# A change to a kernel

A Trainium2 kernel in raw Bass. Each change is traced through the code before it is run; then its result is given, and at the end why.

## The inputs

The reference program's inputs, by name, type and shape:

~~~text
L0_attn_hidden_states: float32 [1, 2048, 512]
L0_attn_w_qkv: float32 [1536, 512]
L0_attn_b_qkv: float32 [1536]
L0_ffn_gate_w: float32 [16, 512]
L0_ffn_sgate_w: float32 [1, 512]
L0_ffn_w13: float32 [16, 704, 512]
L0_ffn_w2: float32 [16, 512, 352]
L0_ffn_shared_gate_up_w: float32 [2816, 512]
L0_ffn_shared_down_w: float32 [512, 1408]
L0_c: float32 [1, 512]
L0_wmod: float32 [512, 3072]
~~~

## The kernel

This version passes the check below. Parts that the changes do not touch are left out, as marked.

~~~python
import numpy as np
import concourse.bass as bass
from concourse import mybir
from concourse.alu_op_type import AluOpType as ALU
from contextlib import ExitStack
F32 = mybir.dt.float32
F32R = mybir.dt.float32r
BF16 = mybir.dt.bfloat16
I32 = mybir.dt.int32
U32 = mybir.dt.uint32
ACT = mybir.ActivationFunctionType
X = mybir.AxisListType.X
P = 128
TOKENS = 2048
DIM = 512
HEADS = 16
HEAD = DIM // HEADS
KC = DIM // P
TT = TOKENS // P
EXPERTS = 16
TOP = 4
# ... lines 22 to 24 left out
MASKED = -1e30
def staged(eng, n, stages, period=2, peeled=0):
    leads = [lead for _, lead in stages]
    start, end = peeled - min(leads), n - max(leads)
    end -= (end - start) % period
    def step(s):
        for stage, lead in stages:
            if 0 <= s + lead < n:
                stage(s + lead, (s + lead) % period)
    for s in range(-max(leads), start):
        step(s)
    with eng.Fori(0, (end - start) // period) as i:
        for u in range(period):
            for stage, lead in stages:
                stage(period * i + (start + u + lead), (start + u + lead) % period)
    for s in range(end, n - min(leads)):
        step(s)
def settle(eng, settled):
    eng.sem_inc(settled, 1)
def tile_of(ap, t):
    if isinstance(t, int):
        return ap[:, t]
    return ap[:, bass.ds(t, 1)].squeeze(1)
def rows_of(dram, t, rows=P):
    return dram[bass.ds(t * rows, rows), :]
def norm_and_project(nc, persist, x, w_qkv_t, b_qkv, rope, c, w_mod_t):
    ctx = ExitStack()
    with ctx:
        def sb(name, shape, dt=F32):
            return ctx.enter_context(nc.sbuf_tensor(name, shape, dt))
        def sem(name):
            return ctx.enter_context(nc.semaphore(name))
# ... lines 57 to 62 left out
        c_rows = sb("c_rows", [P, KC, P])
        x_sb = sb("x_sb", [P, 2, DIM])
# ... lines 65 to 71 left out
        qk_cos = sb("qk_cos", [P, 2, 2 * DIM])
        qk_sin = sb("qk_sin", [P, 2 * DIM])
# ... lines 74 to 79 stand in the diff
        R, V = persist.R, persist.V
        sgn, mag = qk_sin[:, 0:DIM], qk_sin[:, DIM:2 * DIM]
# ... lines 82 to 84 left out
        w_mod = [flat_R[:, j * KC * DIM:(j + 1) * KC * DIM] for j in range(4)]
# ... lines 86 to 90 left out
        x_loaded = [sem(f"x_loaded{i}") for i in range(2)]
# ... lines 92 to 94 left out
        mod_ready = sem("mod_ready")
        w_hi_ready = sem("w_hi_ready")
        w_lo_ready = sem("w_lo_ready")
# ... lines 98 to 109 left out
        vec_step = sem("vec_step")
# ... lines 111 to 116 stand in the diff
        ident_ready = sem("ident_ready")
        block = ctx.enter_context(nc.Block())
        @block.sync
        def _(sync):
            sync.dma_start(cvec[:, 0, :], c).then_inc(c_loaded, 16)
            def load_mod(j):
                sync.dma_start(w_mod[j], w_mod_t[:, j].rearrange("p k n -> p (k n)")).then_inc(wmod_loaded[j], 16)
# ... lines 124 to 136 stand in the diff
            load_x(2, 0)
# ... lines 138 to 145 left out
        def _(pool):
            nc.gpsimd.memset(ident[:], 0.0).then_inc(ident_step, 1)
# ... lines 148 to 153 stand in the diff
                pool.wait_ge(xn_ready, t + 1)
                nc.gpsimd.tensor_tensor(h[:, u], h[:, u], mod[1], ALU.mult).then_inc(h_scaled, 1)
# ... lines 156 to 166 left out
        def _(act):
            act.wait_ge(c_loaded, 16)
# ... lines 169 to 189 stand in the diff
            vec.wait_ge(c_exp, 1)
            nc.vector.tensor_scalar(cvec[:, 2], cvec[:, 1], 1.0, None, ALU.add).then_inc(vec_step, 1)
# ... lines 192 to 260 left out
        @block.tensor
        def _(pe):
# ... lines 263 to 284 stand in the diff
                    for k in range(KC):
                        ks = slice(k * P, (k + 1) * P)
                        ns = slice(n * DIM, (n + 1) * DIM)
                        for m, (a, b) in enumerate(((hT_lo, w_hi), (hT_hi, w_lo), (hT_hi, w_hi))):
# ... lines 289 to 322 stand in the diff
        if n in late:
            events.append(("O", late[n]))
        if n:
            events.append(("A", blocks[n - 1]))
# ... lines 327 to 360 stand in the diff
    with ctx:
        def sb(name, shape, dt=F32):
            return ctx.enter_context(nc.sbuf_tensor(name, shape, dt))
        def psum(name, shape):
            return ctx.enter_context(nc.psum_tensor(name, shape, F32))
# ... lines 366 to 392 stand in the diff
        x_taken = sem("x_taken")
# ... lines 394 to 399 left out
        p_used = sem("p_used")
# ... lines 401 to 462 stand in the diff
            def handle(eng, kind, q, u, e, ahead):
                if kind == "T":
# ... lines 465 to 468 left out
                elif kind == "S":
# ... lines 470 to 472 left out
                    nc.scalar.activation(probs[b][:, :, e["skip"]:], ps_s[b][:, :, e["skip"]:], ACT.Exp,
                                         scale=HEAD ** -0.5).then_inc(p_ready, 1)
# ... lines 475 to 492 stand in the diff
                    eng.wait_ge(m_ready, m + 1)
# ... lines 494 to 500 stand in the diff
                    eng.wait_ge(max_step, head * 2 + 1)
                    nc.vector.tensor_scalar(neg_max[:, 0], row_max[:], -1.0, None, ALU.mult).then_inc(max_step, 1)
# ... lines 503 to 512 stand in the diff
                    o = ps_x[:, 0:SLICE * 2 * (HEAD + 1)].rearrange("p (j h f) -> p j h f", h=2, f=HEAD + 1)
                    nc.vector.reciprocal(o_inv[:], o[:, :, :, HEAD:]).then_inc(inv_ready, 1)
# ... lines 515 to 519 left out
        @block.tensor
        def _(pe):
# ... lines 522 to 529 stand in the diff
                if kind == "T":
                    if e["g"] == 0 and e["kind"] == 0:
# ... lines 532 to 550 stand in the diff
                    eng.wait_ge(neg_ready, q * 2 + (e["hh"] + 1))
                    nc.tensor.transpose(ps_x[0:32, 0:P], neg_max[:].rearrange("p a t -> p (a t)").bitcast(F32),
                                        ident[:]).then_inc(x_ready, 1)
# ... lines 554 to 559 stand in the diff
                    qs = slice(e["s"] * DIM + skip, (e["s"] + 1) * DIM)
                    diagonal = e["kt"] >= SLICE * e["s"]
                    for hh in range(2):
# ... lines 563 to 569 stand in the diff
                    b, n, skip = e["b"] % 2, q * BLOCKS + e["b"], e["skip"]
                    eng.wait_ge(p_ready, n + (1 + CREDITS))
# ... lines 572 to 591 left out
def norm_and_route(nc, persist, x, gates_t):
    ctx = ExitStack()
    with ctx:
        def sb(name, shape, dt=F32):
            return ctx.enter_context(nc.sbuf_tensor(name, shape, dt))
        def sem(name):
            return ctx.enter_context(nc.semaphore(name))
        R, ident = persist.R, persist.ident
        h2T_hi, h2T_lo = persist.wide_hi, persist.wide_lo
        mod = sb("mod2", [P, 3, DIM])
# ... lines 602 to 605 left out
        x1 = sb("x1", [P, 2, DIM])
# ... lines 607 to 622 left out
        picked = sb("picked", [P, TT, TOP, EXPERTS])
# ... lines 624 to 632 left out
        slot_number = sb("slot_number", [P, TT, TOP])
# ... lines 634 to 637 left out
        tile_iota = sb("tile_iota", [P, SLOT_TILES, 1])
# ... lines 639 to 647 stand in the diff
        ps_g = ctx.enter_context(nc.psum_tensor("ps_g", [P, TT, LOGITS], F32))
# ... lines 649 to 651 left out
        x_loaded = [sem(f"x_in_loaded{i}") for i in range(2)]
# ... lines 653 to 671 left out
        exps_ready = sem("exps_ready")
# ... lines 673 to 684 stand in the diff
            sync.dma_start(mod[:], persist.mod_dram[:, 0:3]).then_inc(consts_loaded, 16)
# ... lines 686 to 701 left out
        def _(pool):
# ... lines 703 to 706 left out
            nc.gpsimd.iota(expert_iota[:], [[1, EXPERTS]], base=0, channel_multiplier=0,
                           allow_small_or_imprecise_dtypes=True).then_inc(const_ready, 1)
            nc.gpsimd.iota(full_iota[:], [[SLOTS, MOST]], base=0, channel_multiplier=0,
# ... lines 710 to 716 stand in the diff
            nc.gpsimd.affine_select(out=earlier_tok[:], in_=earlier_tok[:], compare_op=ALU.is_gt, fill=0.0, base=0,
                                    pattern=[[1, P]], channel_multiplier=-1).then_inc(const_ready, 1)
# ... lines 719 to 721 left out
            def modulate(t, u):
                pool.wait_ge(xn_ready, t + 1)
                nc.gpsimd.tensor_tensor(h2[:, u], h2[:, u], mod[:, 2], ALU.mult).then_inc(h2_scaled, 1)
                pool.wait_ge(h2_scaled, t + 1)
# ... lines 726 to 747 stand in the diff
            nc.scalar.activation(gate_hi[:], gate_raw[:], ACT.Copy).then_inc(gate_hi_ready, 1)
            def std(t, u):
# ... lines 750 to 767 left out
        def _(vec):
# ... lines 769 to 799 left out
            def then(instruction):
                steps[0] += 1
                instruction.then_inc(route_step, 1)
                vec.wait_ge(route_step, steps[0])
# ... lines 804 to 835 left out
            then(nc.vector.tensor_tensor(end_tile[:, 0], first_tile[:], n_tiles[:, 0], ALU.add))
            then(nc.vector.tensor_scalar(first_slot[:, 0], first_tile[:], float(SLOTS), None, ALU.mult))
# ... lines 838 to 844 stand in the diff
            then(nc.vector.tensor_scalar(tile_number[:], tile_number[:], float(EXPERTS - 1), None, ALU.min))
            then(nc.vector.tensor_copy(persist.tile_expert[:], tile_number[:]))
# ... lines 847 to 878 left out
CHUNKS = SHARED // P
SPANS = TOKENS // DIM
def shared_expert(nc, persist, w_shared_t):
    GU = KC * 2 * P
    ctx = ExitStack()
    with ctx:
        def sb(name, shape, dt=F32):
            return ctx.enter_context(nc.sbuf_tensor(name, shape, dt))
        def sem(name):
            return ctx.enter_context(nc.semaphore(name))
        h2T_hi, h2T_lo, total = persist.wide_hi, persist.wide_lo, persist.shared_sum
# ... lines 890 to 894 left out
        a_hi = [sb(f"sh_a_hi{i}", [P, DIM], F32R) for i in range(2)]
# ... lines 896 to 901 stand in the diff
        zeroed = sem("sh_zeroed")
# ... lines 903 to 909 left out
        block = ctx.enter_context(nc.Block())
        N = CHUNKS * SPANS
# ... lines 912 to 915 left out
        def _(sync):
            for j in range(2):
                sync.dma_start(raw[j][:], w_shared_t[j]).then_inc(loaded[j], 16)
            def load(j, u):
                sync.wait_ge(w_hi_ready, j - 1)
                sync.wait_ge(w_lo_ready, j - 1)
                sync.dma_start(raw[u][:], w_shared_t[bass.ds(j, 1)].rearrange("o p n -> p (o n)")).then_inc(loaded[u], 16)
            with sync.Fori(0, (CHUNKS - 2) // 2) as i:
# ... lines 924 to 929 stand in the diff
                act.wait_ge(loaded[u], 16 * (j // 2 + 1) if isinstance(j, int) else (j - u) * 8 + 16)
# ... lines 931 to 1001 left out
        def sb(name, shape, dt=F32):
            return ctx.enter_context(nc.sbuf_tensor(name, shape, dt))
        def sem(name):
            return ctx.enter_context(nc.semaphore(name))
        ident = persist.ident
# ... lines 1007 to 1025 left out
        ps_x = ctx.enter_context(nc.psum_tensor("ex_ps_x", [P, KC, SLOTS], F32))
# ... lines 1027 to 1050 left out
        block = ctx.enter_context(nc.Block())
        N = SLOT_TILES
        def arrivals(t, u, each=16):
# ... lines 1054 to 1075 left out
        def _(pool):
            pool.wait_ge(table_ready, 1)
            def gather(t, u):
                if not (isinstance(t, int) and t < 2):
                    pool.wait_ge(x_turned, t - 1)
                nc.gpsimd.tensor_copy(now[u][:], slot_tok[:, 2 * t:2 * t + 2] if isinstance(t, int) else
                                      slot_tok[:, bass.ds(2 * t, 2)]).then_inc(now_ready, 1)
                pool.wait_ge(now_ready, t + 1)
                settle(pool, persist.settled)
                for c in range(2):
                    pool.indirect_dma_start(rows[u][:, c], None, persist.h2_dram,
                                            bass.IndirectOffsetOnAxis(ap=now[u][:, c:c + 1], axis=0)
                                            ).then_inc(gathered[u], 16)
            staged(pool, N, [(gather, 2)], peeled=2)
# ... lines 1090 to 1190 left out
def combine(nc, persist, out):
    ctx = ExitStack()
    with ctx:
        def sb(name, shape, dt=F32):
# ... lines 1195 to 1236 stand in the diff
                for j in range(TOP):
                    pool.indirect_dma_start(picked[u][:, j], None, persist.y_dram,
# ... lines 1239 to 1268 stand in the diff
    def kept(name, shape, dt=F32):
        return nc.dram_tensor(name, shape, dt, kind="Internal").ap()
    persist = Kept()
    persist.mod_dram = kept("mod_dram", [P, 4, DIM])
    persist.x1_dram = kept("x1_dram", [TOKENS, DIM])
    persist.h2_dram = kept("h2_dram", [TOKENS, DIM])
    persist.slot_token = kept("slot_token", [SLOT_TILES * SLOTS, 1], I32)
    persist.y_dram = kept("y_dram", [SLOT_TILES * SLOTS, DIM])
    with ExitStack() as whole:
        persist.settled = whole.enter_context(nc.semaphore("settled"))
        def sb(stack, name, shape, dt=F32):
            return stack.enter_context(nc.sbuf_tensor(name, shape, dt))
# ... lines 1281 to 1288 stand in the diff
            persist.R = sb(attending, "R", [P, TT, 2 * DIM])
# ... lines 1290 to 1294 left out
        persist.shared_sum = sb(whole, "shared_sum", [P, TT, DIM])
# ... lines 1296 to 1341 left out
~~~

## The check

Each version is built for the chip and then run in the instruction-level simulator with its race detector on. The run must end, and the outputs must be finite and agree with the reference within bounds. A version can fail by a data race, a semaphore race, a deadlock, NaN or inf, wrong values, a read of memory that it has not written, or a refusal by the build. The simulator fills memory that was never written with NaN and refuses most reads of bytes that still belong to an earlier tile. The race detector takes semaphore waits and drains, with what follows from them, as order. Queue order serves between TensorE's matmuls and transposes, except in the row-tile case below; on another engine it does not order a compute instruction's write after an earlier compute instruction's read, whatever the distance. It also counts as data races, when nothing orders them, two engines on one PSUM bank and 32-partition quadrant, reads included; two matmuls from different row tiles of one tiling mode into one bank and quadrant; and two Pool instructions in which different Q7 cores both read or both write the same 16 partitions, the cores being counted from each operand's start partition. A wait on an engine's compute instruction covers its earlier compute instructions. Most reads of SBUF or PSUM bytes last written under another tensor's name are refused, padding included.

## Change 1, to the kernel above

~~~diff
--- before.py
+++ after.py
@@ -74,6 +74,7 @@
         ps_t = [ctx.enter_context(nc.psum_tensor(f"ps_t{i}", [P, DIM], F32)) for i in range(2)]
         ps_qkv = [ctx.enter_context(nc.psum_tensor(f"ps_qkv{i}", [P, E3], F32)) for i in range(2)]
         first_mod = sb("first_mod", [P, 2, DIM])
+        ps_mod = [ps_qkv[j // 3][:, (j % 3) * DIM:(j % 3 + 1) * DIM] for j in range(6)]
         later = qk[:].rearrange("p u (j n) -> p (u j) n", n=DIM)
         mod = [first_mod[:, 0], first_mod[:, 1], later[:, 0], later[:, 1], later[:, 2], later[:, 3]]
         ident = persist.ident
@@ -111,6 +112,7 @@
         pool_step = sem("pool_step")
         h_scaled = sem("h_scaled")
         ident_step = sem("ident_step")
+        const_step = sem("const_step")
         gate_step = sem("gate_step")
         gates_ready = sem("gates_ready")
         mod_kept = sem("mod_kept")
@@ -124,13 +126,13 @@
             load_mod(0)
             load_mod(1)
             sync.dma_start(x_sb[:, 0], x[0:P, :]).then_inc(x_loaded[0], 16)
+            sync.dma_start(x_sb[:, 1], x[P:2 * P, :]).then_inc(x_loaded[1], 16)
             for k in range(KC):
                 sync.dma_start(w_raw[k], w_qkv_t[:, k]).then_inc(w_loaded[k], 16)
             sync.dma_start(bias[:], b_qkv.partition_broadcast(P)).then_inc(tables_loaded, 16)
             sync.dma_start(rope_sb[:], rope).then_inc(tables_loaded, 16)
             for j in range(2, 6):
                 load_mod(j)
-            sync.dma_start(x_sb[:, 1], x[P:2 * P, :]).then_inc(x_loaded[1], 16)
             def load_x(t, u):
                 sync.wait_ge(xn_ready, t - 1)
                 sync.dma_start(x_sb[:, u], rows_of(x, t)).then_inc(x_loaded[u], 16)
@@ -148,6 +150,20 @@
             pool.wait_ge(ident_step, 1)
             nc.gpsimd.affine_select(out=ident[:], in_=ident[:], compare_op=ALU.not_equal, fill=1.0, base=0,
                                     pattern=[[-1, P]], channel_multiplier=1).then_inc(ident_ready, 1)
+            ident_bf, mask, own_tile = persist.ident_bf, persist.mask, persist.own_tile
+            nc.gpsimd.memset(ident_bf[:], 0.0).then_inc(const_step, 1)
+            nc.gpsimd.memset(mask[:], 0.0).then_inc(const_step, 1)
+            nc.gpsimd.memset(own_tile[:], 0.0).then_inc(const_step, 1)
+            pool.wait_ge(const_step, 3)
+            nc.gpsimd.affine_select(out=ident_bf[:], in_=ident_bf[:], compare_op=ALU.not_equal, fill=1.0, base=0,
+                                    pattern=[[-1, P]], channel_multiplier=1)
+            nc.gpsimd.affine_select(out=mask[:], in_=mask[:], compare_op=ALU.is_ge, fill=MASKED, base=0,
+                                    pattern=[[-1, P]], channel_multiplier=1)
+            for part in range(2):
+                nc.gpsimd.affine_select(out=own_tile[:], in_=own_tile[:], compare_op=ALU.not_equal, fill=1.0,
+                                        base=-TT * part, pattern=[[-1, TT]],
+                                        channel_multiplier=1).then_inc(const_step, 1)
+                pool.wait_ge(const_step, 4 + part)
             pool.wait_ge(mod_ready, 2)
             pool.wait_ge(tables_loaded, 32)
             def modulate(t, u):
@@ -169,21 +185,22 @@
             nc.scalar.activation(cvec[:, 1], cvec[:, 0], ACT.Exp, scale=-1.0).then_inc(c_exp, 1)
             def evacuate_mod(j):
                 act.wait_ge(mod_summed, j + 1)
-                nc.scalar.activation(mod[j], ps_t[j % 2][:], ACT.Copy,
+                nc.scalar.activation(mod[j], ps_mod[j], ACT.Copy,
                                      bias=1.0 if j in (1, 4) else 0.0).then_inc(mod_ready, 1)
             for k in range(KC):
                 if k < 2:
                     evacuate_mod(k)
                 act.wait_ge(w_loaded[k], 16)
                 nc.scalar.activation(w_hi[:, k], w_raw[k], ACT.Copy).then_inc(w_hi_ready, 1)
-            for j in range(2, 6):
-                evacuate_mod(j)
             def std(t, u):
                 act.wait_ge(var_ready, t + 1)
                 nc.scalar.activation(small[:, 1:2], small[:, 0:1], ACT.Sqrt).then_inc(std_ready, 1)
             def split_hi(t, u):
                 act.wait_ge(hT_summed, t + 1)
                 nc.scalar.activation(hT_hi[:, u], ps_t[u][:], ACT.Copy).then_inc(hT_hi_ready, 1)
+                if isinstance(t, int) and t == 0:
+                    for j in range(2, 6):
+                        evacuate_mod(j)
             staged(act, TT, [(std, 2), (split_hi, 1)])
         @block.vector
         def _(vec):
@@ -263,22 +280,25 @@
             pe.wait_ge(c_ready, 1)
             def modulation(j):
                 pe.wait_ge(wmod_loaded[j], 16)
-                if j >= 2:
-                    pe.wait_ge(mod_ready, j - 1)
                 for k in range(KC):
-                    last = nc.tensor.matmul(ps_t[j % 2][:], c_rows[:, k], w_mod[j][:, k * DIM:(k + 1) * DIM],
+                    last = nc.tensor.matmul(ps_mod[j], c_rows[:, k], w_mod[j][:, k * DIM:(k + 1) * DIM],
                                             start=k == 0, stop=k == KC - 1)
                 last.then_inc(mod_summed, 1)
-            for j in range(6):
-                modulation(j)
+            modulation(0)
+            modulation(1)
             pe.wait_ge(ident_ready, 1)
-            pe.wait_ge(mod_ready, 6)
             def transpose_h(t, u):
                 pe.wait_ge(h_ready, t + 1)
                 for k in range(KC):
                     last = nc.tensor.transpose(ps_t[u][:, k * P:(k + 1) * P], h[:, u, k * P:(k + 1) * P], ident[:])
                 last.then_inc(hT_summed, 1)
+                if isinstance(t, int) and t == 0:
+                    for j in range(2, 6):
+                        modulation(j)
             def project(t, u):
+                if isinstance(t, int) and t == 0:
+                    pe.wait_ge(mod_ready, 6)
+                    pe.wait_ge(w_lo_ready, KC)
                 pe.wait_ge(hT_lo_ready, t + 1)
                 pe.wait_ge(qkv_read, t + 1)
                 for n in range(3):
@@ -289,34 +309,44 @@
                             last = nc.tensor.matmul(ps_qkv[u][:, ns], a[:, u, ks], b[:, k, ns],
                                                     start=k == 0 and m == 0, stop=k == KC - 1 and m == 2)
                 last.then_inc(qkv_summed, 1)
-            pe.wait_ge(w_lo_ready, KC)
             pe.sem_inc(qkv_read, 2)
             staged(pe, TT, [(transpose_h, 1), (project, 0)])
 PAIRS = HEADS // 2
+AHEAD = 1.06
+BEHIND_SLICE = 1.5
 SLICE = 4
 STACK = 3 * HEAD
 def prepare_events():
-    events, m = [], 0
-    for hh in range(2):
-        for g in range(TT // SLICE):
-            for kind in range(2):
-                events.append(("T", dict(hh=hh, kind=kind, g=g)))
-            for qt in range(SLICE * g, SLICE * g + SLICE):
-                end = (qt + 1) * P
-                for n, start in enumerate(range(0, end, DIM)):
-                    stop = min(start + DIM, end)
-                    wide = start if stop - start >= 2 * P or start == 0 else start - P
-                    events.append(("M", dict(hh=hh, qt=qt, n=n, start=start, stop=stop, wide=wide, m=m)))
-                    m += 1
-        events.append(("N", dict(hh=hh, seen=m)))
-    return events, m
-def attend_events():
+    GROUPS = TT // SLICE
+    groups = [(hh, g) for hh in range(2) for g in range(GROUPS)]
+    turn = [[("T", dict(hh=hh, kind=kind, g=g)) for kind in range(2)] for hh, g in groups] + [[]]
+    events, m = list(turn[0]), 0
+    for (hh, g), coming in zip(groups, turn[1:]):
+        scores = []
+        for qt in range(SLICE * g, SLICE * g + SLICE):
+            end = (qt + 1) * P
+            for n, start in enumerate(range(0, end, DIM)):
+                stop = min(start + DIM, end)
+                wide = start if stop - start >= 2 * P or start == 0 else start - P
+                scores.append(("M", dict(hh=hh, g=g, qt=qt, n=n, start=start, stop=stop, wide=wide, m=m)))
+                m += 1
+        if hh == 1 and g == 0:
+            places = ((4, coming[1]), (2, ("N", dict(hh=0))), (1, coming[0]))
+        else:
+            places = tuple(zip((len(scores) // 2 + 1, 1), reversed(coming)))
+        for place, event in places:
+            scores.insert(place, event)
+        events += scores
+        if g == GROUPS - 1:
+            events.append(("R", dict(hh=hh, seen=m)))
+    return events + [("N", dict(hh=1))], m
+def attend_events(first=False, last=False):
     events, b, blocks = [], 0, []
     for s in range(TT // SLICE):
         for kt in range(SLICE * (s + 1)):
             blocks.append(dict(b=b, s=s, kt=kt, skip=max(0, kt - SLICE * s) * P, last=kt == SLICE * (s + 1) - 1))
             b += 1
-    late = {}
+    late = {} if first else {2: dict(s=TT // SLICE - 1, carried=True)}
     for n in range(len(blocks) + 1):
         if n < len(blocks):
             events.append(("S", blocks[n]))
@@ -327,34 +357,39 @@
             if blocks[n - 1]["last"]:
                 events.append(("E", dict(s=blocks[n - 1]["s"], blocks=n)))
                 late[n + 2] = dict(s=blocks[n - 1]["s"])
-    events += [("O", e) for n, e in late.items() if n > len(blocks)]
+    if last:
+        events += [("O", e) for n, e in late.items() if n > len(blocks)]
     return events, b
 def merged(prepare, attend):
-    cost = {"T": 0.25, "M": 1.0, "N": 0.5}
-    total = sum(cost[k] for k, _ in prepare)
-    work = [1 - e["skip"] / DIM / 2 for k, e in attend if k == "S"]
-    out, left, spent, done, n = [], list(prepare), 0.0, 0.0, 0
+    def cost(kind, e):
+        return max(e["stop"] - e["wide"], P) / DIM + 0.1 if kind == "M" else {"T": 0.4, "N": 0.4, "R": 1.2}[kind]
+    def share(kind, e):
+        return {"S": 0.35, "A": 0.65}.get(kind, 0.0) * (1 - e["skip"] / DIM / 2) if kind in "SA" else 0.0
+    total, work = sum(cost(k, e) for k, e in prepare), sum(share(k, e) for k, e in attend)
+    out, left, spent, done = [], list(prepare), 0.0, 0.0
     for kind, e in attend:
         out.append((kind, e))
-        if kind == "S":
-            done += work[n] / sum(work)
-            n += 1
-            while left and spent < total * min(1.0, done * 1.03):
-                spent += cost[left[0][0]]
-                out.append(left.pop(0))
+        done += share(kind, e) / work
+        more = BEHIND_SLICE if kind == "E" else 0.0
+        while left and spent < total * min(1.0, done * AHEAD) + more:
+            spent += cost(*left[0])
+            out.append(left.pop(0))
     return out + left
 def numbered(events):
-    out, use = [], 0
+    out, use, turned = [], 0, {}
     for kind, e in events:
-        out.append((kind, dict(e, use=use)))
+        out.append((kind, dict(e, use=use, turned=turned.get((e["hh"], e["g"])) if kind == "M" else 0)))
         use += kind in "TNO"
+        if kind == "T":
+            turned[e["hh"], e["g"]] = use
     return out, use
 def attention(nc, persist):
     prepare, M_UNITS = prepare_events()
-    attend, BLOCKS = attend_events()
-    both, STEP_USES = numbered(merged(prepare, attend))
+    first, BLOCKS = attend_events(first=True)
+    first, _ = numbered(merged(prepare, first))
+    both, STEP_USES = numbered(merged(prepare, attend_events()[0]))
+    last, _ = numbered(attend_events(last=True)[0])
     prepare, FIRST_USES = numbered(prepare)
-    attend, _ = numbered(attend)
     SLICES = TT // SLICE
     CREDITS = 2
     ctx = ExitStack()
@@ -366,27 +401,23 @@
         def sem(name):
             return ctx.enter_context(nc.semaphore(name))
         R, V, ident = persist.R, persist.V, persist.ident
+        ident_bf, mask, own_tile = persist.ident_bf, persist.mask, persist.own_tile
         qT = [[persist.wide_hi[:, 2 * i + j] for j in range(2)] for i in range(2)]
         kT = [[persist.wide_lo[:, 2 * i + j] for j in range(2)] for i in range(2)]
-        stack = [sb("k_stack", [P, TT, STACK], F32R), sb("q_stack", [P, TT, STACK], F32R)]
+        stack = [[sb(f"{name}_stack{hh}", [P, TT, STACK], F32R) for name in "kq"] for hh in range(2)]
         v_pair = [sb(f"v_pair{i}", [P, TT, 2, HEAD + 1]) for i in range(2)]
         probs = [sb(f"probs{i}", [P, 2, DIM]) for i in range(2)]
         part_max = sb("part_max", [P, TT, SLICE])
         row_max = sb("row_max", [P, TT])
         neg_max = sb("neg_max", [P, 2, TT], F32R)
-        own_tile = sb("own_tile", [32, TT, P], BF16)
-        ident_bf = sb("ident_bf", [P, P], BF16)
-        mask_qk = sb("mask_qk", [P, P], BF16)
-        mask_kq = sb("mask_kq", [P, P], BF16)
         o_sb = sb("o_sb", [HEAD + 1, 2, DIM])
         o_inv = sb("o_inv", [P, SLICE, 2, 1])
         ps_s = [psum(f"ps_s{i}", [P, 2, DIM]) for i in range(2)]
         ps_m = [psum(f"ps_m{i}", [P, DIM]) for i in range(2)]
         ps_o = psum("ps_o", [P, DIM])
         ps_x = psum("ps_x", [P, DIM])
-        const_step = sem("const_step")
-        const_ready = sem("const_ready")
         rows_set = sem("rows_set")
+        part_set = sem("part_set")
         stack_ready = sem("stack_ready")
         v_ready = sem("v_ready")
         x_ready = sem("x_ready")
@@ -401,62 +432,53 @@
         o_taken = sem("o_taken")
         inv_ready = sem("inv_ready")
         block = ctx.enter_context(nc.Block())
+        BUILD = 6
+        def build(eng, q, hh):
+            done = (q * 2 + hh) * BUILD
+            for kind, (parts, low) in enumerate((((0, 1), 2), ((0, 2), 1))):
+                col = (1 - kind) * DIM + q * (2 * HEAD) + hh * HEAD
+                src = R[:, :, bass.ds(col, HEAD)]
+                dst = [stack[hh][kind][:, :, n * HEAD:(n + 1) * HEAD] for n in range(3)]
+                for n in parts:
+                    eng.tensor_copy(dst[n], src).then_inc(stack_ready, 1)
+                eng.wait_ge(stack_ready, done + 3 * kind + 2)
+                settle(eng, persist.settled)
+                eng.tensor_tensor(dst[low], src, dst[0].bitcast(F32), ALU.subtract).then_inc(stack_ready, 1)
         def walk(handle):
             def run(eng):
                 def step(p, u, events):
                     for kind, e in events:
-                        ahead = FIRST_USES + p * STEP_USES + e["use"]
-                        if kind in "TMN":
+                        ahead = FIRST_USES + e["use"] if events is first else p * STEP_USES + (FIRST_USES - 1 + e["use"])
+                        if kind in "TMRN":
                             handle(eng, kind, p + 1, 1 - u, e, ahead)
+                        elif "carried" in e:
+                            handle(eng, kind, p - 1, 1 - u, e, ahead)
                         else:
                             handle(eng, kind, p, u, e, ahead)
                 for kind, e in prepare:
                     handle(eng, kind, 0, 0, e, e["use"])
-                with eng.Fori(0, PAIRS // 2 - 1) as i:
-                    for u in (0, 1):
-                        step(2 * i + u, u, both)
+                step(0, 0, first)
+                with eng.Fori(0, PAIRS // 2 - 2) as i:
+                    for u in (1, 0):
+                        step(2 * i + (2 - u), u, both)
+                step(PAIRS - 3, 1, both)
                 step(PAIRS - 2, 0, both)
-                step(PAIRS - 1, 1, attend)
+                step(PAIRS - 1, 1, last)
             return run
         @block.gpsimd
         def _(pool):
-            nc.gpsimd.memset(own_tile[:], 0.0).then_inc(const_step, 1)
-            nc.gpsimd.memset(ident_bf[:], 0.0).then_inc(const_step, 1)
-            nc.gpsimd.memset(mask_qk[:], 0.0).then_inc(const_step, 1)
-            nc.gpsimd.memset(mask_kq[:], 0.0).then_inc(const_step, 1)
-            BUILD = 6
-            def build(q, hh):
-                done = (q * 2 + hh) * BUILD
-                for kind, (parts, low) in enumerate((((0, 1), 2), ((0, 2), 1))):
-                    col = (1 - kind) * DIM + q * (2 * HEAD) + hh * HEAD
-                    src = R[:, :, bass.ds(col, HEAD)]
-                    dst = [stack[kind][:, :, n * HEAD:(n + 1) * HEAD] for n in range(3)]
-                    for n in parts:
-                        nc.gpsimd.tensor_copy(dst[n], src).then_inc(stack_ready, 1)
-                    pool.wait_ge(stack_ready, done + 3 * kind + 2)
-                    settle(pool, persist.settled)
-                    nc.gpsimd.tensor_tensor(dst[low], src, dst[0].bitcast(F32), ALU.subtract).then_inc(stack_ready, 1)
-            pool.wait_ge(const_step, 4)
-            build(0, 0)
-            nc.gpsimd.affine_select(out=ident_bf[:], in_=ident_bf[:], compare_op=ALU.not_equal, fill=1.0, base=0,
-                                    pattern=[[-1, P]], channel_multiplier=1).then_inc(const_ready, 1)
-            nc.gpsimd.affine_select(out=mask_qk[:], in_=mask_qk[:], compare_op=ALU.is_ge, fill=MASKED, base=0,
-                                    pattern=[[-1, P]], channel_multiplier=1).then_inc(const_ready, 1)
-            nc.gpsimd.affine_select(out=mask_kq[:], in_=mask_kq[:], compare_op=ALU.is_ge, fill=MASKED, base=0,
-                                    pattern=[[1, P]], channel_multiplier=-1).then_inc(const_ready, 1)
-            for part in range(2):
-                nc.gpsimd.affine_select(out=own_tile[:], in_=own_tile[:], compare_op=ALU.not_equal, fill=1.0,
-                                        base=-TT * part, pattern=[[-1, TT], [0, P]],
-                                        channel_multiplier=1).then_inc(const_ready, 1)
-                pool.wait_ge(const_ready, 4 + part)
             def handle(eng, kind, q, u, e, ahead):
                 if kind == "T" and e["g"] == TT // SLICE - 1 and e["kind"] == 1:
                     eng.wait_ge(x_ready, ahead + 1)
                     if e["hh"] == 0:
                         nc.gpsimd.tensor_copy(v_pair[u][:], V[:, :, bass.ds(q * 2, 2), :]).then_inc(v_ready, 1)
-                        build(q, 1)
-                    elif not isinstance(q, int) or q < PAIRS - 1:
-                        build(q + 1, 0)
+                    if not isinstance(q, int) or q < PAIRS - 1:
+                        build(nc.gpsimd, q + 1, e["hh"])
+            for i in range(2):
+                for j in range(2):
+                    nc.gpsimd.memset(kT[i][j][STACK:P, :].bitcast(F32), 1.0).then_inc(rows_set, 1)
+            pool.wait_ge(stack_ready, BUILD)
+            build(nc.gpsimd, 0, 1)
             walk(handle)(pool)
         @block.scalar
         def _(act):
@@ -475,18 +497,13 @@
                 elif kind == "E":
                     eng.wait_ge(p_used, q * BLOCKS + (e["blocks"] + CREDITS))
                     eng.wait_ge(x_ready, ahead)
-                    for hh in range(2):
-                        nc.scalar.activation(o_sb[:, hh], ps_o[64 * hh:64 * hh + HEAD + 1, :],
-                                             ACT.Copy).then_inc(o_taken, 1)
+                    nc.scalar.activation(o_sb[:, 0], ps_o[0:HEAD + 1, :], ACT.Copy).then_inc(o_taken, 1)
             walk(handle)(act)
         @block.vector
         def _(vec):
-            for i in range(2):
-                for j in range(2):
-                    nc.vector.memset(kT[i][j][STACK:P, :].bitcast(F32), 1.0).then_inc(rows_set, 1)
-            nc.vector.memset(part_max[:], -3e38).then_inc(rows_set, 1)
-            vec.wait_ge(rows_set, 5)
-            vec.wait_ge(const_ready, 5)
+            build(nc.vector, 0, 0)
+            nc.vector.memset(part_max[:], -3e38).then_inc(part_set, 1)
+            vec.wait_ge(part_set, 1)
             def handle(eng, kind, q, u, e, ahead):
                 if kind == "M":
                     m = q * M_UNITS + e["m"]
@@ -494,7 +511,7 @@
                     nc.vector.reduce_max(part_max[:, e["qt"], e["n"]:e["n"] + 1],
                                          ps_m[e["m"] % 2][:, e["start"] - e["wide"]:e["stop"] - e["wide"]],
                                          X).then_inc(m_taken, 1)
-                elif kind == "N":
+                elif kind == "R":
                     head = q * 2 + e["hh"]
                     eng.wait_ge(m_taken, q * M_UNITS + (e["seen"] + CREDITS))
                     nc.vector.reduce_max(row_max[:], part_max[:], X).then_inc(max_step, 1)
@@ -503,10 +520,16 @@
                     eng.wait_ge(max_step, head * 2 + 2)
                     nc.vector.scalar_tensor_tensor(neg_max[:, 1], row_max[:], -1.0, neg_max[:, 0].bitcast(F32),
                                                    ALU.mult, ALU.subtract).then_inc(neg_ready, 1)
+                elif kind == "N":
                     eng.wait_ge(x_ready, ahead + 1)
                     nc.vector.tensor_tensor(qT[u][e["hh"]][STACK:P, :].rearrange("p (t n) -> p t n", n=P),
-                                            ps_x[0:32, 0:P].unsqueeze(1).to_broadcast([32, TT, P]), own_tile[:],
+                                            ps_x[0:32, 0:P].unsqueeze(1).to_broadcast([32, TT, P]),
+                                            own_tile[:].unsqueeze(2).to_broadcast([32, TT, P]),
                                             ALU.mult).then_inc(x_taken, 1)
+                elif kind == "E":
+                    eng.wait_ge(p_used, q * BLOCKS + (e["blocks"] + CREDITS))
+                    eng.wait_ge(x_ready, ahead)
+                    nc.vector.tensor_copy(o_sb[:, 1], ps_o[64:64 + HEAD + 1, :]).then_inc(o_taken, 1)
                 elif kind == "O":
                     s = e["s"]
                     eng.wait_ge(x_ready, ahead + 1)
@@ -522,8 +545,6 @@
             pe.sem_inc(m_taken, CREDITS)
             pe.sem_inc(p_ready, CREDITS)
             pe.sem_inc(p_used, CREDITS)
-            pe.wait_ge(const_ready, 5)
-            pe.wait_ge(rows_set, 5)
             def handle(eng, kind, q, u, e, ahead):
                 if kind in "TNO":
                     eng.wait_ge(x_taken, ahead)
@@ -532,19 +553,19 @@
                         eng.wait_ge(stack_ready, (q * 2 + (e["hh"] + 1)) * 6)
                     for j in range(SLICE):
                         last = nc.tensor.transpose(ps_x[0:STACK, j * P:(j + 1) * P],
-                                                   stack[e["kind"]][:, SLICE * e["g"] + j, :].bitcast(F32), ident[:])
+                                                   stack[e["hh"]][e["kind"]][:, SLICE * e["g"] + j, :].bitcast(F32), ident[:])
                     last.then_inc(x_ready, 1)
                 elif kind == "M":
                     m, start, stop = q * M_UNITS + e["m"], e["wide"], e["stop"]
                     qs = slice(e["qt"] * P, (e["qt"] + 1) * P)
                     bank = ps_m[e["m"] % 2]
                     diagonal = stop == (e["qt"] + 1) * P
-                    eng.wait_ge(x_taken, ahead)
+                    eng.wait_ge(x_taken, ahead - e["use"] + e["turned"])
                     eng.wait_ge(m_taken, m + 1)
                     last = nc.tensor.matmul(bank[:, 0:stop - start], qT[u][e["hh"]][0:STACK, qs],
                                             kT[u][e["hh"]][0:STACK, start:stop], start=True, stop=not diagonal)
                     if diagonal:
-                        last = nc.tensor.matmul(bank[:, stop - start - P:stop - start], ident_bf[:], mask_qk[:],
+                        last = nc.tensor.matmul(bank[:, stop - start - P:stop - start], ident_bf[:], mask[:],
                                                 start=False, stop=True)
                     last.then_inc(m_ready, 1)
                 elif kind == "N":
@@ -554,6 +575,7 @@
                 elif kind == "S":
                     b, n, skip = e["b"] % 2, q * BLOCKS + e["b"], e["skip"]
                     if e["b"] == 0:
+                        eng.wait_ge(rows_set, 4)
                         eng.wait_ge(x_taken, ahead)
                         eng.wait_ge(v_ready, q + 1)
                     eng.wait_ge(p_ready, n + 1)
@@ -563,7 +585,7 @@
                         last = nc.tensor.matmul(ps_s[b][:, hh, skip:], kT[u][hh][:, e["kt"] * P:(e["kt"] + 1) * P],
                                                 qT[u][hh][:, qs], start=True, stop=not diagonal)
                         if diagonal:
-                            last = nc.tensor.matmul(ps_s[b][:, hh, skip:skip + P], ident_bf[:], mask_kq[:],
+                            last = nc.tensor.matmul(ps_s[b][:, hh, skip:skip + P], mask[:], ident_bf[:],
                                                     start=False, stop=True)
                     last.then_inc(s_ready, 1)
                 elif kind == "A":
@@ -639,9 +661,6 @@
         before = sb("before", [P, EXPERTS, EXPERTS])
         earlier_tok = sb("earlier_tok", [P, P], BF16)
         ones_bf = sb("ones_bf", [P, P], BF16)
-        token_id = sb("token_id", [P, TT], I32)
-        put_slot = sb("put_slot", [P, 2, TOP], I32)
-        put_token = sb("put_token", [P, 2, 1], I32)
         no_token = sb("no_token", [P, SLOT_TILES * 2], I32)
         ps_t = [ctx.enter_context(nc.psum_tensor(f"ps_h{i}", [P, DIM], F32)) for i in range(2)]
         ps_l = [ctx.enter_context(nc.psum_tensor(f"ps_l{i}", [P, DIM], F32)) for i in range(2)]
@@ -673,12 +692,9 @@
         route_step = sem("route_step")
         member_ready = sem("member_ready")
         counted = sem("counted")
-        slots_ready = sem("slots_ready")
         const_step = sem("const2_step")
         const_ready = sem("const2_ready")
-        put_copied = sem("put_copied")
         cleared = sem("cleared")
-        put = [sem(f"put{i}") for i in range(2)]
         block = ctx.enter_context(nc.Block())
         @block.sync
         def _(sync):
@@ -710,7 +726,7 @@
                            allow_small_or_imprecise_dtypes=True).then_inc(const_ready, 1)
             nc.gpsimd.iota(tile_iota[:], [[1, SLOT_TILES]], base=0, channel_multiplier=0,
                            allow_small_or_imprecise_dtypes=True).then_inc(const_ready, 1)
-            nc.gpsimd.iota(token_id[:], [[P, TT]], base=0, channel_multiplier=1).then_inc(const_ready, 1)
+            nc.gpsimd.iota(persist.token_id[:], [[P, TT]], base=0, channel_multiplier=1).then_inc(const_ready, 1)
             pool.wait_ge(const_step, 2)
             nc.gpsimd.affine_select(out=before[:], in_=before[:], compare_op=ALU.is_gt, fill=0.0, base=0,
                                     pattern=[[1, EXPERTS], [-1, EXPERTS]], channel_multiplier=0).then_inc(const_ready, 1)
@@ -726,22 +742,6 @@
                 nc.gpsimd.tensor_tensor(h2[:, u], h2[:, u], mod[:, 1], ALU.add).then_inc(h2_ready, 1)
             staged(pool, TT, [(modulate, 2)])
             pool.wait_ge(cleared, 16)
-            pool.wait_ge(slots_ready, 1)
-            def enter(t, u):
-                done = 16 * TOP * (t // 2) if isinstance(t, int) else (t - u) * (8 * TOP)
-                pool.wait_ge(put[u], done)
-                nc.gpsimd.tensor_copy(put_slot[:, u], tile_of(persist.slots, t)).then_inc(put_copied, 1)
-                nc.gpsimd.tensor_copy(put_token[:, u], token_id[:, t:t + 1] if isinstance(t, int) else
-                                      token_id[:, bass.ds(t, 1)]).then_inc(put_copied, 1)
-                pool.wait_ge(put_copied, 2 * t + 2)
-                settle(pool, persist.settled)
-                for j in range(TOP):
-                    pool.indirect_dma_start(persist.slot_token,
-                                            bass.IndirectOffsetOnAxis(ap=put_slot[:, u, j:j + 1], axis=0),
-                                            put_token[:, u], None).then_inc(put[u], 16)
-            staged(pool, TT, [(enter, 0)])
-            for u in range(2):
-                pool.wait_ge(put[u], 16 * TOP * (TT // 2))
         @block.scalar
         def _(act):
             act.wait_ge(consts_loaded, 32)
@@ -838,7 +838,7 @@
             then(nc.vector.tensor_tensor(slot_of[:], ps_pos[:], first_slot[:].to_broadcast([P, TT, EXPERTS]), ALU.add))
             then(nc.vector.tensor_tensor(picked[:], chosen[:], slot_of[:].unsqueeze(2).to_broadcast(each), ALU.mult))
             then(nc.vector.reduce_sum(slot_number[:], picked[:], X))
-            nc.vector.tensor_copy(persist.slots[:], slot_number[:]).then_inc(slots_ready, 1)
+            then(nc.vector.tensor_copy(persist.slots[:], slot_number[:]))
             tall = [P, SLOT_TILES, EXPERTS]
             then(nc.vector.tensor_tensor(passed[:], end_tile[:].to_broadcast(tall), tile_iota[:].to_broadcast(tall), ALU.is_le))
             then(nc.vector.reduce_sum(tile_number[:], passed[:], X))
@@ -896,6 +896,10 @@
         a_lo = [sb(f"sh_a_lo{i}", [P, DIM], F32R) for i in range(2)]
         ps_gu = [ctx.enter_context(nc.psum_tensor(f"ps_gu{i}", [P, 2, DIM], F32)) for i in range(2)]
         ps_y = [ctx.enter_context(nc.psum_tensor(f"ps_y{i}", [P, DIM], F32)) for i in range(4)]
+        put_slot = [sb(f"put_slot{i}", [P, TOP], I32) for i in range(2)]
+        put_token = [sb(f"put_token{i}", [P, 1], I32) for i in range(2)]
+        put_copied = sem("put_copied")
+        put = [sem(f"put{i}") for i in range(2)]
         loaded = [sem(f"sh_loaded{i}") for i in range(2)]
         w_hi_ready = sem("sh_hi_ready")
         w_lo_ready = sem("sh_lo_ready")
@@ -924,6 +928,23 @@
                 for u in (0, 1):
                     load(2 * i + 2 + u, u)
             load(CHUNKS - 1, 0)
+        @block.gpsimd
+        def _(pool):
+            def enter(t, u):
+                if not (isinstance(t, int) and t < 2):
+                    pool.wait_ge(put[u], 16 * TOP * (t // 2) if isinstance(t, int) else (t - u) * (8 * TOP))
+                nc.gpsimd.tensor_copy(put_slot[u][:], tile_of(persist.slots, t)).then_inc(put_copied, 1)
+                nc.gpsimd.tensor_copy(put_token[u][:], persist.token_id[:, t:t + 1] if isinstance(t, int) else
+                                      persist.token_id[:, bass.ds(t, 1)]).then_inc(put_copied, 1)
+                pool.wait_ge(put_copied, 2 * t + 2)
+                settle(pool, persist.settled)
+                for j in range(TOP):
+                    pool.indirect_dma_start(persist.slot_token,
+                                            bass.IndirectOffsetOnAxis(ap=put_slot[u][:, j:j + 1], axis=0),
+                                            put_token[u][:], None).then_inc(put[u], 16)
+            staged(pool, TT, [(enter, 0)], peeled=2)
+            for u in range(2):
+                pool.wait_ge(put[u], 16 * TOP * (TT // 2))
         @block.scalar
         def _(act):
             def split_weights(j, u):
@@ -1195,42 +1216,43 @@
             return ctx.enter_context(nc.sbuf_tensor(name, shape, dt))
         def sem(name):
             return ctx.enter_context(nc.semaphore(name))
+        RING = 4
         gate_b = sb("gate_b", [P, DIM])
-        at = [sb(f"at{i}", [P, TOP], I32) for i in range(2)]
-        picked = [sb(f"picked_rows{i}", [P, TOP, DIM]) for i in range(2)]
-        x1 = [sb(f"x1_in{i}", [P, DIM]) for i in range(2)]
-        mixed = [sb(f"mixed{i}", [P, DIM]) for i in range(2)]
-        result = [sb(f"result{i}", [P, DIM]) for i in range(2)]
+        at = [sb(f"at{i}", [P, TOP], I32) for i in range(RING)]
+        picked = [sb(f"picked_rows{i}", [P, TOP, DIM]) for i in range(RING)]
+        x1 = [sb(f"x1_in{i}", [P, DIM]) for i in range(RING)]
+        mixed = [sb(f"mixed{i}", [P, DIM]) for i in range(RING)]
+        result = [sb(f"result{i}", [P, DIM]) for i in range(RING)]
         gate_loaded = sem("gate_b_loaded")
-        x1_loaded = [sem(f"x1_loaded{i}") for i in range(2)]
+        x1_loaded = [sem(f"x1_loaded{i}") for i in range(RING)]
         at_ready = sem("at_ready")
-        picked_in = [sem(f"picked_in{i}") for i in range(2)]
+        picked_in = [sem(f"picked_in{i}") for i in range(RING)]
+        mix_base = sem("mix_base")
         mix_step = sem("mix_step")
         gated = sem("gated")
         result_ready = sem("result_ready")
-        stored = [sem(f"stored{i}") for i in range(2)]
+        stored = [sem(f"stored{i}") for i in range(RING)]
         block = ctx.enter_context(nc.Block())
-        MIX = 1 + TOP
         def arrivals(t, u, each=16):
-            return each * (t // 2 + 1) if isinstance(t, int) else (t - u) * (each // 2) + each
+            return each * (t // RING + 1) if isinstance(t, int) else (t - u) * (each // RING) + each
         @block.sync
         def _(sync):
             sync.dma_start(gate_b[:], persist.mod_dram[:, 3]).then_inc(gate_loaded, 16)
             def load(t, u):
-                if not (isinstance(t, int) and t < 2):
-                    sync.wait_ge(result_ready, t - 1)
+                if not (isinstance(t, int) and t < RING):
+                    sync.wait_ge(result_ready, t + (1 - RING))
                 sync.dma_start(x1[u][:], rows_of(persist.x1_dram, t)).then_inc(x1_loaded[u], 16)
             def store(t, u):
                 sync.wait_ge(result_ready, t + 1)
                 sync.dma_start(rows_of(out, t), result[u][:]).then_inc(stored[u], 16)
-            staged(sync, TT, [(load, 1), (store, -1)])
-            for u in range(2):
-                sync.wait_ge(stored[u], 16 * (TT // 2))
+            staged(sync, TT, [(load, 2), (store, -1)], RING, peeled=RING)
+            for u in range(RING):
+                sync.wait_ge(stored[u], 16 * (TT // RING))
         @block.gpsimd
         def _(pool):
             def gather(t, u):
-                if not (isinstance(t, int) and t < 2):
-                    pool.wait_ge(mix_step, MIX * t - MIX)
+                if not (isinstance(t, int) and t < RING):
+                    pool.wait_ge(mix_step, TOP * t - TOP * (RING - 1))
                 nc.gpsimd.tensor_copy(at[u][:], tile_of(persist.slots, t)).then_inc(at_ready, 1)
                 pool.wait_ge(at_ready, t + 1)
                 settle(pool, persist.settled)
@@ -1239,30 +1261,36 @@
                                             bass.IndirectOffsetOnAxis(ap=at[u][:, j:j + 1], axis=0)
                                             ).then_inc(picked_in[u], 16)
             pool.wait_ge(gate_loaded, 16)
-            staged(pool, TT, [(gather, 1)], peeled=2)
+            staged(pool, TT, [(gather, 1)], RING, peeled=RING)
+        @block.scalar
+        def _(act):
+            def scale_shared(t, u):
+                if not (isinstance(t, int) and t < RING):
+                    act.wait_ge(gated, t + (1 - RING))
+                gate = persist.shared_gate[:, t:t + 1] if isinstance(t, int) else persist.shared_gate[:, bass.ds(t, 1)]
+                nc.scalar.activation(mixed[u][:], tile_of(persist.shared_sum, t), ACT.Copy, scale=gate).then_inc(mix_base, 1)
+            staged(act, TT, [(scale_shared, 0)], RING, peeled=RING)
         @block.vector
         def _(vec):
             vec.wait_ge(gate_loaded, 16)
+            def add_expert(t, u, j):
+                vec.wait_ge(mix_step, t * TOP + j)
+                nc.vector.scalar_tensor_tensor(mixed[u][:], picked[u][:, j], tile_of(persist.top_weight, t)[:, j:j + 1],
+                                               mixed[u][:], ALU.mult, ALU.add).then_inc(mix_step, 1)
             def mix(t, u):
-                s = t * MIX
-                if not (isinstance(t, int) and t < 2):
-                    vec.wait_ge(gated, t - 1)
-                gate = persist.shared_gate[:, t:t + 1] if isinstance(t, int) else persist.shared_gate[:, bass.ds(t, 1)]
-                nc.vector.tensor_scalar(mixed[u][:], tile_of(persist.shared_sum, t), gate, None, ALU.mult).then_inc(mix_step, 1)
+                vec.wait_ge(mix_base, t + 1)
                 vec.wait_ge(picked_in[u], arrivals(t, u, 16 * TOP))
-                for j in range(TOP):
-                    vec.wait_ge(mix_step, s + (j + 1))
-                    nc.vector.scalar_tensor_tensor(mixed[u][:], picked[u][:, j], tile_of(persist.top_weight, t)[:, j:j + 1],
-                                                   mixed[u][:], ALU.mult, ALU.add).then_inc(mix_step, 1)
-            def finish(t, u):
-                vec.wait_ge(mix_step, MIX * t + MIX)
-                if not (isinstance(t, int) and t < 2):
+                add_expert(t, u, 0)
+            def gate_result(t, u):
+                if not (isinstance(t, int) and t < RING):
                     vec.wait_ge(stored[u], arrivals(t, u) - 16)
                 nc.vector.tensor_tensor(result[u][:], mixed[u][:], gate_b[:], ALU.mult).then_inc(gated, 1)
+            def add_residual(t, u):
                 vec.wait_ge(gated, t + 1)
                 vec.wait_ge(x1_loaded[u], arrivals(t, u))
                 nc.vector.tensor_tensor(result[u][:], result[u][:], x1[u][:], ALU.add).then_inc(result_ready, 1)
-            staged(vec, TT, [(mix, 0), (finish, -1)])
+            staged(vec, TT, [(mix, 0), (gate_result, -1), (lambda t, u: add_expert(t, u, 1), 0), (add_residual, -1),
+                             (lambda t, u: add_expert(t, u, 2), 0), (lambda t, u: add_expert(t, u, 3), 0)], RING, peeled=RING)
 class Kept:
     pass
 def adaln_block(nc, x, w_qkv_t, b_qkv, rope, c, w_mod_t, gates_t, w_shared_t, w_experts, w_tails, out):
@@ -1281,8 +1309,12 @@
         persist.wide_hi = sb(whole, "wide_hi", [P, KC, TOKENS], F32R)
         persist.wide_lo = sb(whole, "wide_lo", [P, KC, TOKENS], F32R)
         persist.ident = sb(whole, "ident", [P, P])
+        persist.ident_bf = sb(whole, "ident_bf", [P, P], BF16)
+        persist.mask = sb(whole, "mask", [P, P], BF16)
+        persist.own_tile = sb(whole, "own_tile", [32, TT], BF16)
         persist.top_weight = sb(whole, "top_weight", [P, TT, 8])
         persist.slots = sb(whole, "slots", [P, TT, TOP], I32)
+        persist.token_id = sb(whole, "token_id", [P, TT], I32)
         persist.shared_gate = sb(whole, "shared_gate", [P, TT])
         persist.tile_expert = sb(whole, "tile_expert", [P, SLOT_TILES], I32)
         with ExitStack() as attending:
~~~

### Trace

1. Inventory, in diff order.
 - norm_and_project: `ps_mod` views into the banks of `ps_qkv`; new `const_step`; the load of `x_sb[:, 1]` moves earlier; Pool builds `ident_bf`, `mask`, `own_tile`; ACT moves `evacuate_mod(2..5)` into `split_hi`; PE moves `modulation(2..5)` into `transpose_h`, and its waits on `mod_ready` 6 and `w_lo_ready` into `project`.
 - Events: `prepare_events`, `attend_events`, `merged`, `numbered` are reordered, with a new "R" and a carried "O".
 - attention: four `stack` buffers, `build` on Vector or Pool, `rows_set` on Pool, `part_set`, "E" split between ACT and Vector.
 - norm_and_route and shared_expert: the `enter` scatter moves to the later block; `token_id` persists.
 - combine: rings of 4, `mix_base` on ACT, Vector stages interleaved.
 - Persist: `ident_bf`, `mask`, `own_tile`, `token_id`.

2. PSUM for `ps_mod`: `ps_qkv[j // 3][:, (j % 3) * DIM:...]` gives 512 fp32 each, exactly one bank; two tensors of three banks plus two `ps_t` banks make eight. Each modulation has its own bank, so dropping `pe.wait_ge(mod_ready, j - 1)` costs nothing among the six.

3. Pool constants. Three memsets raise `const_step` to 3, which is waited. `own_tile` is selected, waited at 4, selected again, waited at 5. The selects of `ident_bf` and `mask` have no increment, but the wait at 4 covers earlier Pool instructions. Closed.

4. Where does `split_hi(0)` run on ACT? `staged(act, TT, [(std, 2), (split_hi, 1)])` has `peeled=0`, period 2. `start = 0 - min(2, 1) = -1`. `end = 16 - 2 = 14`; `(14 + 1) % 2 = 1`, so `end = 13`. The peeled prologue is `range(-2, -1)`, the single step -2: `std(0)` runs, and `split_hi` would be -1, skipped. Everything from s = -1 up to `end` is inside `eng.Fori`, with `stage(period * i + (start + u + lead), ...)`. There `split_hi` receives `2 * i + 0` for u = 0: tile 0 on the first trip, but built from the loop variable.

5. Is that argument a Python int? The code itself distinguishes the cases, as in `isinstance(t, int) ... else (t - u) * 8 ...`, and `tile_of` uses `bass.ds(t, 1)` for the other. So `isinstance(t, int) and t == 0` is false in the loop. The epilogue is `range(13, 15)`, where `split_hi` takes 14 and 15, ints but not 0. Hence the body `for j in range(2, 6): evacuate_mod(j)` is never emitted.

6. Count `mod_ready`. The only visible increment is in `evacuate_mod`, which is still called for k = 0 and 1. The semaphore ends at 2. `mod[2..5]`, the slices of `later` in `qk`, are never written as modulation values.

7. PE side. `staged(pe, TT, [(transpose_h, 1), (project, 0)])`: `start = 0`, the prologue is `range(-1, 0)`, so step -1 gives `transpose_h(0)` with a true int, and `modulation(2..5)` is emitted; `mod_summed` reaches 6. `project(0)` is at s = 0, inside the loop, so its `pe.wait_ge(mod_ready, 6)` and `pe.wait_ge(w_lo_ready, KC)` are never emitted either. The visible wait on 6 is therefore no source of a hang.

8. Who else needs the four missing values? `persist.mod_dram` is [P, 4, DIM], read later as `persist.mod_dram[:, 0:3]` and `[:, 3]`, and `mod_kept` exists in this block. The storing DMA must read `mod[2..5]` once they are evacuated. Its wait lies in omitted lines. The before version raised `mod_ready` to 6, one per slice, so any wait for those slices needs more than 2. Such a wait never passes now, and a `mod_kept` wait before `qk` is reused would hang with it. If there were no such wait, unwritten bytes of `qk` would be read.

9. Is there an earlier race on `w_lo` in `project(0)`? The dropped wait ordered the weights. `pe.wait_ge(hT_lo_ready, t + 1)` covers earlier instructions of whichever engine makes `hT_lo`; whether that engine also makes `w_lo` is in omitted lines. The race stays possible, not shown. The projection overwriting `ps_mod` has no conflicting reader for j >= 2, because those evacuations do not exist.

10. Attention numbering. `first` has one "O" fewer than `both`: its base is `FIRST_USES`, and for p = 1 the base is `STEP_USES + FIRST_USES - 1`, which agrees. `turned` is taken after each "T", so "M" waits for its own group. `stack_ready`: Vector reaches 6, Pool waits `BUILD` and continues to 12, then later builds follow in the order (1,0), (1,1). Closed.

11. Pool memsets of `kT[..][STACK:P]` start at partition 96 and are counted from there, so core 0 serves 96 to 111. `build(nc.gpsimd, 0, 1)` starts at partition 0, so core 6 serves 96 to 111. Only `stack_ready` is waited between; nothing waits `rows_set` on Pool. That is a further race under the check's Pool rule, but in a later block.

12. SBUF in attention, bytes per partition: wide 65536, R 65536, V (taken as 16 x 16 x 33 fp32) 33792, own buffers 45792, printed small persistent ones 1952: 212608, plus `tile_expert`. The limit is about 208 KiB. Tight; `tile_expert` is 4 bytes per slot tile and its count is omitted, so no refusal can be shown.

13. The scatter now in shared_expert: the first two trips are peeled, later ones wait `put[u]`; 16 * 4 * (t // 2) equals `(t - u) * 32`. The final waits ask 512 per buffer. Slots and `token_id` come from the previous block. Closed.

14. combine, last trip. `gate_result(t - 1)` has no `mix_step` wait of its own; `add_expert(t, 0)` ahead of it waits `4t`. At s = 16 `mix` is out of range, so `gate_result(15)` reads `mixed[3]` right after `add_expert(15, 3)` with only a `stored` wait of 48. The Trainium skill's Vector page says the drain does not make a same-engine read-after-write safe. A real race, but in the last block.

15. Ranking. The missing evacuations are certain on every schedule and sit in the first block: `mod_ready` stops at 2 while the four stored slices need 6. The races of steps 11 and 14 come later. The expected first failure is a wait that is never met, with the exact waiting line in omitted code.

Verdict before the run: it deadlocks (chance of passing: 3 in 100).

### Result

The version deadlocked.

~~~text
DeadlockException: Deadlock detected!
simulate(): machine quiescent with 46 timeline(s) still parked — deadlock:
  core 0 I-160: parked on SemWait { wait: SyncWait { sync_type: semaphore, id: 129, ant_name: Some("qk_ready"), wait_mode: sem_ge_reg, wait_value: None, wait_reg: Some("Pool_tmp_157") }, receive_overhead_ns: 8 }
  core 0 I-239: parked on SemWait { wait: SyncWait { sync_type: semaphore, id: 121, ant_name: Some("var_ready"), wait_mode: sem_ge_reg, wait_value: None, wait_reg: Some("Activation_tmp_236") }, receive_overhead_ns: 8 }
  core 0 I-320: parked on SemWait { wait: SyncWait { sync_type: semaphore, id: 118, ant_name: Some("mod_ready"), wait_mode: sem_ge_imm, wait_value: Some(3), wait_reg: None }, receive_overhead_ns: 7 }
  core 0 I-584: parked on SemWait { wait: SyncWait { sync_type: semaphore, id: 130, ant_name: Some("qkv_read"), wait_mode: sem_ge_reg, wait_value: None, wait_reg: Some("PE_tmp_580") }, receive_overhead_ns: 29 }
[cut]
~~~

## Trying a fix

Steps 4 to 8 found it: I-320 wants `mod_ready` 3, which stops at 2. A repair must make tile 0 a Python int in both guarded stages, so `peeled=1` for ACT and PE. The orders missing in steps 11 and 14 are supplied too.

~~~diff
--- before.py
+++ after.py
@@ -202,5 +202,5 @@
                     for j in range(2, 6):
                         evacuate_mod(j)
-            staged(act, TT, [(std, 2), (split_hi, 1)])
+            staged(act, TT, [(std, 2), (split_hi, 1)], peeled=1)
         @block.vector
         def _(vec):
@@ -311,5 +311,5 @@
                 last.then_inc(qkv_summed, 1)
             pe.sem_inc(qkv_read, 2)
-            staged(pe, TT, [(transpose_h, 1), (project, 0)])
+            staged(pe, TT, [(transpose_h, 1), (project, 0)], peeled=1)
 PAIRS = HEADS // 2
 AHEAD = 1.06
@@ -478,4 +478,5 @@
                 for j in range(2):
                     nc.gpsimd.memset(kT[i][j][STACK:P, :].bitcast(F32), 1.0).then_inc(rows_set, 1)
+            pool.wait_ge(rows_set, 4)
             pool.wait_ge(stack_ready, BUILD)
             build(nc.gpsimd, 0, 1)
@@ -1283,4 +1284,5 @@
                 add_expert(t, u, 0)
             def gate_result(t, u):
+                vec.wait_ge(mix_step, TOP * t + TOP)
                 if not (isinstance(t, int) and t < RING):
                     vec.wait_ge(stored[u], arrivals(t, u) - 16)
~~~

ACT then loops over steps 0 to 13 and PE over 1 to 14, seven trips each, with `split_hi(0)` and `project(0)` peeled. The evacuations raise `mod_ready` to 6 and both PE waits exist. The two added waits ask for counts that earlier instructions always reach. The risk is a left-out user: a `w_mod` slice in a buffer that `split_hi(0)` writes, or a `mod_kept` wait placed too early. Chance of passing: 70 in 100.

The patched version passed the check.

The run confirms that the deadlock is gone and the check passes; it was not run on a chip. ACT's `peeled=1` emits the four missing evacuations and so cures the deadlock. PE's emits the two guarded waits of `project(0)`: the deadlock did not come from their absence, but with the evacuations back they keep `project(0)` from overwriting a bank that `evacuate_mod(2)` still reads. Both edits keep the moved modulations. The "must" of the try is too strong: the modulations and evacuations could also stand outside `staged`, as before, which would take back the move. No run tested alone PE's `peeled=1` or the waits for steps 11 and 14. The `rows_set` wait gives up the overlap of Pool's memsets with its first `build`; `gate_result(15)` now waits for `add_expert(15, 3)`. The forecast's risk about `w_mod` and `mod_kept` was a guess at left-out lines.

## Why change 1 failed

The rule comes from the code: in this kernel's calls `staged` passes a Python int only in the steps that it unrolls, so a stage guarded by `isinstance(t, int) and t == 0` must meet tile 0 there. In the earlier kernel the evacuations stood in a plain `for j in range(2, 6)` outside `staged`, where no loop value could hide them. A chip would hang too, since no instruction in that program raises the count to 3; not run.

The trace in hindsight. Steps 4 to 6 decided it, and they hold. Step 8 rested on left-out lines for the waiting instruction; the message confirms a wait that 2 cannot meet. Step 12's space doubt is settled: the version was built.

The faults of steps 11 and 14 lie in later blocks and were not reached in the first run. Step 9's possible weight race lies in code that was reached: `pe.sem_inc(qkv_read, 2)` lets `project(0)` and `project(1)` pass their `qkv_read` wait, so the PE parked on `qkv_read` had run both. The part of the message shown reports no race. In the patched version `peeled=1` on PE restores `pe.wait_ge(w_lo_ready, KC)` in `project(0)`, `pool.wait_ge(rows_set, 4)` closes step 11's Pool race, and `vec.wait_ge(mix_step, TOP * t + TOP)` orders step 14's read of `mixed[3]` by `gate_result(15)`.

To carry over. When work is moved into a loop stage behind `isinstance(t, int) and t == 0`, compute the unrolled prologue range for that engine's leads and `peeled`, and check that the stage receives tile 0 there; then recount the semaphore that the moved work raises.
